# A change to a kernel

A Trainium2 kernel in Tile for eight cores. Each change is traced through the code before it is run; then its result is given, and at the end why.

## The inputs

From the reference program:

~~~python
kernel_name = 'mk_adj_resnorm_d2_adj_256_fabafa'
def setup_float32(seed: int = 0):
    np.random.seed(seed)
    _w = jnp.asarray
    def _rec_inputs():
        import jax
        import jax.numpy as jnp
        _gk = jax.random.key(0)
        x = -0.0002928 + 1 * jax.random.normal(jax.random.fold_in(_gk, 1), (16, 1024, 256), jnp.float32)
        _a = jax.random.bernoulli(jax.random.fold_in(_gk, 2), 0.03125, (1024, 1024))
        _a = jnp.logical_or(_a, jnp.swapaxes(_a, -1, -2))
        _a = jnp.logical_or(_a, jnp.eye(1024, dtype=bool))
        _af = _a.astype(jnp.float32)
        _af = _af * jax.random.uniform(jax.random.fold_in(_gk, 3), (1024, 1024), jnp.float32, 0.05, 5.06092)
        adj = _af
        return x, adj
    x, adj = _rec_inputs()
    def _L0_gnn_setup():
        import jax, jax.numpy as jnp
        import numpy as np
        HEADS = 4
        key = jax.random.key(0)
        k1, k2, k3 = jax.random.split(key, 3)
        B, N, C = (16, 1024, 256)
        x = jax.random.normal(k1, (B, N, C), dtype=jnp.float32)
        para = jnp.ones((1, C, 32, 32), dtype=jnp.float32)
        adj = jax.random.normal(k2, (N, N), dtype=jnp.float32)
        kv_w = jax.random.normal(k3, (C, 2 * C), dtype=jnp.float32) * 0.02
        return {'x': x, 'para': para, 'adj': adj, 'kv_w': kv_w}
    _L0_gnn_all = _L0_gnn_setup()
    _L0_gnn_in = {k: v for k, v in _L0_gnn_all.items() if k in ('para', 'kv_w', )}
    del _L0_gnn_all
    def _L1_gnn_setup():
        import jax, jax.numpy as jnp
        import numpy as np
        EPS = 1e-05
        def _batchnorm(x, gamma, beta):
            mu = jnp.mean(x, axis=0)
            var = jnp.var(x, axis=0)
            return (x - mu) * jax.lax.rsqrt(var + EPS) * gamma + beta
        key = jax.random.key(0)
        ks = jax.random.split(key, 4)
        b, n, d, h, o = (32, 2048, 256, 512, 256)
        features = jax.random.normal(ks[0], (b, n, d), dtype=jnp.float32)
        A = jax.random.uniform(ks[1], (n, n), dtype=jnp.float32)
        lim1 = float(np.sqrt(6.0 / (d + h)))
        W1 = jax.random.uniform(ks[2], (h, d), minval=-lim1, maxval=lim1, dtype=jnp.float32)
        b1 = jnp.zeros((h,), jnp.float32)
        lim2 = float(np.sqrt(6.0 / (h + o)))
        W2 = jax.random.uniform(ks[3], (o, h), minval=-lim2, maxval=lim2, dtype=jnp.float32)
        b2 = jnp.zeros((o,), jnp.float32)
        g1 = jnp.ones((h,), jnp.float32)
        be1 = jnp.zeros((h,), jnp.float32)
        g2 = jnp.ones((o,), jnp.float32)
        be2 = jnp.zeros((o,), jnp.float32)
        return {'features': features, 'A': A, 'W1': W1, 'b1': b1, 'g1': g1, 'be1': be1, 'W2': W2, 'b2': b2, 'g2': g2, 'be2': be2}
    _L1_gnn_all = _L1_gnn_setup()
    _L1_gnn_in = {k: v for k, v in _L1_gnn_all.items() if k in ('W1', 'b1', 'g1', 'be1', 'W2', 'b2', 'g2', 'be2', )}
    del _L1_gnn_all
    return {
        "x": x,
        "adj": adj,
        "L0_gnn_para": _L0_gnn_in["para"],
        "L0_gnn_kv_w": _L0_gnn_in["kv_w"],
        "L1_gnn_W1": _L1_gnn_in["W1"],
        "L1_gnn_b1": _L1_gnn_in["b1"],
        "L1_gnn_g1": _L1_gnn_in["g1"],
        "L1_gnn_be1": _L1_gnn_in["be1"],
        "L1_gnn_W2": _L1_gnn_in["W2"],
        "L1_gnn_b2": _L1_gnn_in["b2"],
        "L1_gnn_g2": _L1_gnn_in["g2"],
        "L1_gnn_be2": _L1_gnn_in["be2"],
    }
def setup_inputs():
    return {k: jnp.asarray(v).astype(jnp.bfloat16) for k, v in setup_float32(0).items()}
~~~

## The kernel

This version passes the check below. Parts that the changes do not touch are left out, as marked.

~~~python
# ... lines 1 to 5 stand in the diff
    PhysicalAddress,
    get_dma_mask_from_physical,
    logical_to_physical_core_id,
)
from concourse.masks import make_identity
NODE = TRN2_NUM_CORES_PER_NODE
BF = mybir.dt.bfloat16
F32 = mybir.dt.float32
ACT = mybir.ActivationFunctionType
ALU = mybir.AluOpType
AX = mybir.AxisListType
B = 2
N = 1024
C = 256
T = 8
H = 4
# ... lines 22 to 28 stand in the diff
    return {"x": (("core_a", "core_b", "hbm"), None, None)}
def kernel(tc, ins, outs):
# ... lines 31 to 41 stand in the diff
        nc.vector.memset(eps_t[:], EPS)
        x1 = keep.tile([128, B, T, C], BF, name="x1")
        W1T = keep.tile([128, 2, HID], BF, name="W1T")
        W2T = keep.tile([128, 4, C], BF, name="W2T")
        g1 = keep.tile([128, 4], BF, name="g1")
        be1 = keep.tile([128, 4], BF, name="be1")
        g2 = keep.tile([128, 2], BF, name="g2")
# ... lines 49 to 55 stand in the diff
            AT = ep.tile([128, T, N], BF, name="AT")
            para = ep.tile([128, 2, N], BF, name="para")
            kvw = ep.tile([128, 2, 2 * C], BF, name="kvw")
            kT = ep.tile([128, B, 2, N], BF, name="kT")
# ... lines 60 to 70 stand in the diff
            av = adj_d.rearrange("(t p) m -> p t m", p=128)
# ... lines 72 to 81 stand in the diff
                )
            nc.sync.dma_start_transpose(out=W1T[:], in_=ins["L1_gnn_W1"][:, :])
            nc.sync.dma_start_transpose(out=W2T[:], in_=ins["L1_gnn_W2"][:, :])
            nc.sync.dma_start(out=g1[:], in_=ins["L1_gnn_g1"].rearrange("(k p) -> p k", p=128))
            nc.sync.dma_start(out=be1[:], in_=ins["L1_gnn_be1"].rearrange("(k p) -> p k", p=128))
            nc.sync.dma_start(out=g2[:], in_=ins["L1_gnn_g2"].rearrange("(k p) -> p k", p=128))
# ... lines 88 to 343 stand in the diff
            nc.vector.memset(trip[:], float(B * N))
            for i in range(nt):
                nc.vector.bn_aggr(mv[:, i, :], st[:, i, :, :])
            nc.vector.tensor_copy(trip[:, :, 1], mv[:, :, 0])
            nc.vector.tensor_scalar(out=trip[:, :, 2], in0=mv[:, :, 1], scalar1=float(B * N), scalar2=None, op0=ALU.mult)
            slots = keep.tile([128, 8, nt, 3], F32, name=f"slots{name}")
            with tc.collective(replica_groups=[list(range(8))], shared_outs=[slots[:]], sems=1) as cc:
                inc = cc.remote_dma_broadcast_einops(
                    slots[:].rearrange("p r n k -> p r (n k)"), trip[:].rearrange("p n k -> p (n k)"),
                    remote_sem=cc.sems[0], repeat="R p f -> S p R f",
                )
                cc.wait_inc(cc.sems[0], inc, acquire=[slots[:]])
            gm = keep.tile([128, nt, 2], F32, name=f"gm{name}")
            for i in range(nt):
                nc.vector.bn_aggr(gm[:, i, :], slots[:, :, i, :])
            return gm
        def scale_shift(gm, g, be, nt, name):
            sd = keep.tile([128, nt], F32, name=f"sd{name}")
            nc.scalar.activation(out=sd[:], in_=gm[:, :, 1], func=ACT.Sqrt, bias=eps_t[:, 0:1])
            nc.vector.reciprocal(sd[:], sd[:])
            s = keep.tile([128, nt], F32, name=f"s{name}")
            t = keep.tile([128, nt], F32, name=f"t{name}")
            nc.vector.tensor_tensor(out=s[:], in0=sd[:], in1=g[:], op=ALU.mult)
            nc.vector.tensor_tensor(out=t[:], in0=gm[:, :, 0], in1=s[:], op=ALU.mult)
            nc.vector.tensor_tensor(out=t[:], in0=be[:], in1=t[:], op=ALU.subtract)
            return s, t
        gm1 = exchange(st1[:], 4, 2 * B, "a")
        s1, t1 = scale_shift(gm1, g1, be1, 4, "a")
        with tc.sbuf_pool(name="late", bufs=1) as lp, tc.sbuf_pool(name="lw", bufs=3) as lw:
            parts = [lp.tile([128, 8, PT_, C], BF, name=f"part{i}") for i in range(PIECES)]
            hr = lp.tile([128, 4, B, N], BF, name="hr")
            oraw = lp.tile([128, 2, B * N], BF, name="oraw")
            yT = lp.tile([128, 2, B * N], BF, name="yT")
            fin = [lp.tile([128, PT_, C], BF, name=f"fin{i}") for i in range(PIECES)]
            st2 = lp.tile([128, 2, 4, 6], F32, name="st2")
            hv = hraw[:].rearrange("p h b n -> p h (b n)")
            hrv = hr[:].rearrange("p h b n -> p h (b n)")
            for ch in range(4):
                sl = slice(ch * 512, (ch + 1) * 512)
                for ht in range(4):
                    if ht < 2:
                        nc.scalar.activation(
                            out=hrv[:, ht, sl], in_=hv[:, ht, sl], func=ACT.Relu, scale=s1[:, ht : ht + 1],
                            bias=t1[:, ht : ht + 1],
                        )
                    else:
                        tmp = lw.tile([128, 512], BF, name="tmp")
                        nc.vector.tensor_scalar(
                            out=tmp[:], in0=hv[:, ht, sl], scalar1=s1[:, ht : ht + 1], scalar2=t1[:, ht : ht + 1],
                            op0=ALU.mult, op1=ALU.add,
                        )
                        nc.vector.tensor_scalar(out=hrv[:, ht, sl], in0=tmp[:], scalar1=0.0, scalar2=None, op0=ALU.max)
                for ot in range(2):
                    ps = misc()
                    for k in range(4):
                        nc.tensor.matmul(
                            ps[:], lhsT=W2T[:, k, ot * 128 : (ot + 1) * 128], rhs=hrv[:, k, sl],
                            start=(k == 0), stop=(k == 3),
                        )
                    nc.vector.bn_stats(st2[:, ot, ch, :], ps[:])
                    nc.scalar.copy(out=oraw[:, ot, sl], in_=ps[:])
            gm2 = exchange(st2[:], 2, 4, "b")
            s2, t2 = scale_shift(gm2, g2, be2, 2, "b")
            x1v = x1[:].rearrange("p b t c -> p (b t) c")
            with tc.collective(
                replica_groups=[list(range(8))], shared_outs=[p[:] for p in parts], sems=PIECES
            ) as cc:
                for pc in range(PIECES):
                    sl = slice(pc * 512, (pc + 1) * 512)
                    for ot in range(2):
                        nc.vector.tensor_scalar(
                            out=yT[:, ot, sl], in0=oraw[:, ot, sl], scalar1=s2[:, ot : ot + 1],
                            scalar2=t2[:, ot : ot + 1], op0=ALU.mult, op1=ALU.add,
                        )
                    ps2 = [misc((128, 2, C)) for _ in range(2)]
                    s6 = lw.tile([128, PT_, 6], F32, name="s6l")
                    mv = lw.tile([128, PT_, 2], F32, name="mvl")
                    for i in range(PT_):
                        tt = pc * PT_ + i
                        p = ps2[i // 2][:, i % 2, :]
                        nc.tensor.matmul(p, lhsT=ident[:], rhs=x1v[:, tt, :], start=(i % 2 == 0), stop=False)
                        for ot in range(2):
                            nc.tensor.matmul(
                                ps2[i // 2][:, i % 2, ot * 128 : (ot + 1) * 128],
                                lhsT=yT[:, ot, tt * 128 : (tt + 1) * 128], rhs=ident[:], start=False,
                                stop=(i % 2 == 1 and ot == 1),
                            )
                    for i in range(PT_):
                        nc.vector.bn_stats(s6[:, i, :], ps2[i // 2][:, i % 2, :])
                        nc.vector.bn_aggr(mv[:, i, :], s6[:, i, :])
                    sd = lw.tile([128, PT_], F32, name="sdl")
                    nm = lw.tile([128, PT_], F32, name="nml")
                    nc.scalar.activation(out=sd[:], in_=mv[:, :, 1], func=ACT.Sqrt, bias=eps_t[:, 0:1])
                    nc.vector.reciprocal(sd[:], sd[:])
                    nc.vector.scalar_tensor_tensor(
                        out=nm[:], in0=mv[:, :, 0], scalar=-1.0, in1=sd[:], op0=ALU.mult, op1=ALU.mult
                    )
                    for i in range(PT_):
                        p = ps2[i // 2][:, i % 2, :]
                        nc.scalar.activation(
                            out=fin[pc][:, i, :], in_=p, func=ACT.Identity, scale=sd[:, i : i + 1], bias=nm[:, i : i + 1]
                        )
                for arm in tc.SwitchCoreId([mybir.EngineType.Pool], n=2 * NODE):
# ... lines 447 to 453 left out
                    dst = logical_to_physical_core_id(lg - rank, arm.node_id_4, trn_type="TRN2")
                    mask = get_dma_mask_from_physical(arm.pa.phys, dst)
                    pa = PhysicalAddress.from_phys(dst)
                    for i in range(PIECES):
                        cc.remote_dma_fused(
                            [
                                remote_transfer(
                                    dst_ids=[DstId(rid=pa.rid, pnc=pa.pnc)], dma_engine_mask=mask,
                                    remote_sem=cc.sems[i].sem, src=fin[i][:], dst=parts[i][:, rank, :, :],
# ... lines 463 to 467 left out
            with tc.If(pid == 0):
                k = 0
                for i in range(PIECES):
                    for r in range(8):
                        src = fin[i][:] if r == 0 else parts[i][:, r, :, :]
                        eng = nc.sync if k % 2 == 0 else nc.scalar
                        k += 1
                        eng.dma_start(out=ov[:, r, i * PT_ : (i + 1) * PT_, :], in_=src)
def recv_total(arm):
    lg0 = arm.logical % NODE - arm.logical % 8
    dst = logical_to_physical_core_id(lg0, arm.node_id_4, trn_type="TRN2")
    total = 0
    for r in range(1, 8):
        src = logical_to_physical_core_id(lg0 + r, arm.node_id_4, trn_type="TRN2")
        total += bin(get_dma_mask_from_physical(src, dst)).count("1")
    return total
~~~

## The check

Each version is built for the chip and then run in the instruction-level simulator with its race detector on. The run must end, and the outputs must be finite and agree with the reference within bounds. A version can fail by a data race, a semaphore race, a deadlock, NaN or inf, wrong values, a read of memory that it has not written, or a refusal by the build. The simulator fills memory that was never written with NaN and refuses most reads of bytes that still belong to an earlier tile. Tile gives a tile its slot at its first write; tiles of one tag take their slots in the order in which the code first writes them, while other ready work may be reordered; a deadlock over slots is found when the kernel is built.

## Change 1, to the kernel above

~~~diff
--- before.py
+++ after.py
@@ -1,5 +1,5 @@
 import numpy as np
-from concourse import bass, mybir
+from concourse import dve_ops, mybir
 from concourse.kernels.custom_comms.operand import DstId, remote_transfer
 from concourse.libnrt import (
     TRN2_NUM_CORES_PER_NODE,
@@ -22,7 +22,8 @@
 HD = 64
 HID = 512
 EPS = 1e-5
-SM_SCALE = 2.0 * (1.0 + 1e-6) / (np.sqrt(HD) + 1e-6)
+FMAX = 3.4028234e38
+SM_SCALE = 1.0 * (1.0 + 1e-6) / (np.sqrt(HD) + 1e-6)
 PIECES = 4
 PT_ = B * T // PIECES
 def input_shard_spec():
@@ -31,11 +32,16 @@
     nc = tc.nc
     out = outs[0]
     x_d, adj_d = ins["x"], ins["adj"]
+    ET = mybir.EngineType
     with tc.sbuf_pool(name="keep", bufs=1) as keep, tc.psum_pool(name="psx", bufs=2) as psx, tc.psum_pool(
         name="pso", bufs=1
     ) as pso, tc.psum_pool(name="psm", bufs=2) as psm:
         def misc(shape=(128, 512), dt=F32):
             return psm.tile(list(shape), dt, name="misc")
+        def xtile():
+            return psx.tile([128, 2, 512], F32, name="X")
+        def otile():
+            return pso.tile([128, 2, 4, 128], F32, name="O")
         ident = keep.tile([128, 128], BF, name="ident")
         make_identity(nc, ident[:])
         eps_t = keep.tile([128, 1], F32, name="eps_t")
@@ -49,7 +55,7 @@
         be2 = keep.tile([128, 2], BF, name="be2")
         hraw = keep.tile([128, 4, B, N], BF, name="hraw")
         st1 = keep.tile([128, 4, 2 * B, 6], F32, name="st1")
-        with tc.sbuf_pool(name="early", bufs=1) as ep, tc.sbuf_pool(name="work", bufs=3) as wp:
+        with tc.sbuf_pool(name="early", bufs=1) as ep, tc.sbuf_pool(name="work", bufs=2) as wp:
             xs = ep.tile([128, B, T, C], BF, name="xs")
             xT = ep.tile([128, B, 2, N], BF, name="xT")
             adj = ep.tile([128, T, N], BF, name="adj")
@@ -60,11 +66,10 @@
             qT = ep.tile([128, B, 2, N], BF, name="qT")
             va = ep.tile([128, B, T, H, HD + 1], BF, name="va")
             att = ep.tile([128, B, T, C], BF, name="att")
-            yy = ep.tile([128, B, T, C], BF, name="yy")
             fs = ep.tile([128, B, T, C], BF, name="fs")
             aggT = ep.tile([128, B, 2, N], BF, name="aggT")
             drow = ep.tile([128, N], F32, name="drow")
-            rec = ep.tile([128, B, H, T], F32, name="rec")
+            rec = ep.tile([128, B, 2, 2, 2, 4], F32, name="rec")
             nc.sync.dma_start_transpose(out=xT[:, 0, :, :], in_=x_d[0, :, :])
             nc.scalar.dma_start(out=kvw[:], in_=ins["L0_gnn_kv_w"].rearrange("(k p) o -> p k o", p=128))
             nc.scalar.dma_start(out=xs[:, 0, :, :], in_=x_d[0, :, :].rearrange("(t p) c -> p t c", p=128))
@@ -72,10 +77,10 @@
             for i in range(4):
                 nc.sync.dma_start(out=adj[:, 2 * i : 2 * i + 2, :], in_=av[:, 2 * i : 2 * i + 2, :])
             nc.sync.dma_start_transpose(out=xT[:, 1, :, :], in_=x_d[1, :, :])
-            nc.scalar.dma_start(out=xs[:, 1, :, :], in_=x_d[1, :, :].rearrange("(t p) c -> p t c", p=128))
-            nc.scalar.dma_start(
+            nc.sync.dma_start(
                 out=para[:], in_=ins["L0_gnn_para"].rearrange("a (k p) h w -> p (a k) (h w)", p=128)
             )
+            nc.sync.dma_start(out=xs[:, 1, :, :], in_=x_d[1, :, :].rearrange("(t p) c -> p t c", p=128))
             for i in range(4):
                 nc.sync.dma_start_transpose(
                     out=AT[:, :, i * 256 : (i + 1) * 256], in_=adj_d[i * 256 : (i + 1) * 256, :]
@@ -88,256 +93,340 @@
             nc.sync.dma_start(out=be2[:], in_=ins["L1_gnn_be2"].rearrange("(k p) -> p k", p=128))
             invc = ep.tile([128, 128], BF, name="invc")
             nc.vector.memset(invc[:], 1.0 / C)
+            invh = ep.tile([128, 128], BF, name="invh")
+            nc.vector.memset(invh[:], 0.5 / C)
             onec = ep.tile([128, 1], BF, name="onec")
             nc.vector.memset(onec[:], 1.0)
+            warm = fs[:, 0, 0:2, :].rearrange("p t c -> p (t c)")
+            nc.gpsimd.memset(warm, 0.0)
+            mhalf = ep.tile([128, T], F32, name="mhalf")
+            nc.vector.memset(mhalf[:], -0.5)
+            ones_f = ep.tile([128, 128], F32, name="ones_f")
+            nc.gpsimd.memset(ones_f[:], 1.0)
             nc.gpsimd.memset(va[:, :, :, :, HD : HD + 1], 1.0)
             cn = ep.tile([128, B, T], F32, name="cn")
             ncn = ep.tile([128, B, T], F32, name="ncn")
-            crow, chalf, W = {}, {}, {}
-            def channel_mean(b):
-                crow[b] = wp.tile([128, N], F32, name="crow", bufs=1)
-                chalf[b] = wp.tile([128, N], F32, name="chalf", bufs=1)
-                for hf in range(2):
-                    ps = misc()
+            crow, W = {}, {}
+            def mm(out_ap, lhsT, rhs, start, stop):
+                nc.tensor.matmul(out_ap, lhsT=lhsT, rhs=rhs, start=start, stop=stop)
+            def rowmean(ps, b, w):
+                for hf in range(2):
                     for k in range(2):
-                        nc.tensor.matmul(
-                            ps[:], lhsT=invc[:], rhs=xT[:, b, k, hf * 512 : (hf + 1) * 512],
-                            start=(k == 0), stop=(k == 1),
-                        )
-                    sl = slice(hf * 512, (hf + 1) * 512)
-                    nc.scalar.copy(out=crow[b][:, sl], in_=ps[:])
-                    nc.vector.tensor_scalar(out=chalf[b][:, sl], in0=ps[:], scalar1=0.5, scalar2=None, op0=ALU.mult)
+                        mm(ps[:, hf, :], w[:], xT[:, b, k, hf * 512 : (hf + 1) * 512], k == 0, k == 1)
+            def colmean(b, neg):
                 pc = misc()
                 for t in range(T):
                     for k in range(2):
-                        nc.tensor.matmul(
-                            pc[:, t : t + 1], lhsT=xT[:, b, k, t * 128 : (t + 1) * 128], rhs=invc[:, 0:1],
-                            start=(t == 0 and k == 0), stop=(t == T - 1 and k == 1),
+                        mm(
+                            pc[:, t : t + 1], xT[:, b, k, t * 128 : (t + 1) * 128], invc[:, 0:1],
+                            t == 0 and k == 0, t == T - 1 and k == 1,
                         )
                 nc.vector.tensor_copy(cn[:, b, :], pc[:, 0:T])
-                nc.vector.tensor_scalar(out=ncn[:, b, :], in0=pc[:, 0:T], scalar1=-1.0, scalar2=None, op0=ALU.mult)
-            def w_tile(b, t, abs_on_act, mult_on_pool):
+                nc.vector.tensor_scalar(out=ncn[:, b, :], in0=pc[:, 0:T], scalar1=neg, scalar2=None, op0=ALU.mult)
+            def q_evac(b, ct, hf, ps_ap):
+                sl = slice(hf * 512, (hf + 1) * 512)
+                nc.vector.custom_op(
+                    dve_ops.TENSOR_MUL_SAT, out=qT[:, b, ct, sl], in0=ps_ap, in1=para[:, ct, sl], s0=FMAX, s1=0.0
+                )
+            def kT_mm(ps_ap, b, hp, hf):
+                for k in range(2):
+                    mm(ps_ap, kvw[:, k, hp * 128 : (hp + 1) * 128], xT[:, b, k, hf * 512 : (hf + 1) * 512], k == 0, k == 1)
+            def v_piece(b, t2):
+                ps = misc((128, 2, C))
+                for i in range(2):
+                    for k in range(2):
+                        mm(
+                            ps[:, i, :], xT[:, b, k, (2 * t2 + i) * 128 : (2 * t2 + i + 1) * 128],
+                            kvw[:, k, C : 2 * C], i == 0 and k == 0, i == 1 and k == 1,
+                        )
+                nc.vector.tensor_copy(
+                    va[:, b, 2 * t2 : 2 * t2 + 2, :, 0:HD], ps[:].rearrange("p t (h d) -> p t h d", h=H)
+                )
+            def kT_piece(b, hp, hf):
+                ps = misc()
+                kT_mm(ps[:], b, hp, hf)
+                nc.vector.tensor_copy(kT[:, b, hp, hf * 512 : (hf + 1) * 512], ps[:])
+            def w0_tile(t, abs_on_act):
                 sg = wp.tile([128, N], BF, name="sg")
-                u = wp.tile([128, N], F32, name="u", bufs=2)
-                W[b, t] = wp.tile([128, N], BF, name="W", bufs=12)
+                u = wp.tile([128, N], F32, name="u")
+                W[0, t] = wp.tile([128, N], BF, name="W", bufs=9)
                 if abs_on_act:
-                    nc.scalar.activation(out=u[:], in_=crow[b][:], func=ACT.Abs, bias=ncn[:, b, t : t + 1])
+                    nc.scalar.activation(out=u[:], in_=crow[0][:], func=ACT.Abs, bias=ncn[:, 0, t : t + 1])
                     nc.scalar.activation(out=sg[:], in_=u[:], func=ACT.Sigmoid, scale=-1.0)
                 else:
                     nc.vector.scalar_tensor_tensor(
-                        out=u[:], in0=crow[b][:], scalar=cn[:, b, t : t + 1], in1=chalf[b][:],
+                        out=u[:], in0=crow[0][:], scalar=cn[:, 0, t : t + 1],
+                        in1=chalf0[:].rearrange("p h n -> p (h n)"), op0=ALU.min, op1=ALU.subtract,
+                    )
+                    nc.scalar.activation(out=sg[:], in_=u[:], func=ACT.Sigmoid, scale=2.0, bias=ncn[:, 0, t : t + 1])
+                nc.vector.tensor_tensor(out=W[0, t][:], in0=sg[:], in1=adj[:, t, :], op=ALU.mult)
+            U1 = {}
+            def u1_tile(t, on_pool):
+                if on_pool:
+                    u = wp.tile([128, N], F32, name="up")
+                    nc.gpsimd.tensor_scalar(
+                        out=u[:], in0=crow[1][:], scalar1=cn[:, 1, t : t + 1], scalar2=2.0, op0=ALU.min, op1=ALU.mult
+                    )
+                    nc.gpsimd.tensor_tensor(out=u[:], in0=u[:], in1=crow[1][:], op=ALU.subtract)
+                    U1[t] = (u, 0.5)
+                else:
+                    u = wp.tile([128, N], F32, name="u")
+                    nc.vector.scalar_tensor_tensor(
+                        out=u[:], in0=crow[1][:], scalar=cn[:, 1, t : t + 1], in1=chalf1[:],
                         op0=ALU.min, op1=ALU.subtract,
                     )
-                    nc.scalar.activation(out=sg[:], in_=u[:], func=ACT.Sigmoid, scale=2.0, bias=ncn[:, b, t : t + 1])
-                eng = nc.gpsimd if mult_on_pool else nc.vector
-                eng.tensor_tensor(out=W[b, t][:], in0=sg[:], in1=adj[:, t, :], op=ALU.mult)
-            def kv(b):
-                for hp in range(2):
-                    for hf in range(2):
-                        ps = misc()
-                        for k in range(2):
-                            nc.tensor.matmul(
-                                ps[:], lhsT=kvw[:, k, hp * 128 : (hp + 1) * 128],
-                                rhs=xT[:, b, k, hf * 512 : (hf + 1) * 512], start=(k == 0), stop=(k == 1),
-                            )
-                        nc.any.tensor_copy(kT[:, b, hp, hf * 512 : (hf + 1) * 512], ps[:])
-                for t2 in range(4):
-                    ps = misc((128, 2, C))
-                    for i in range(2):
-                        for k in range(2):
-                            nc.tensor.matmul(
-                                ps[:, i, :], lhsT=xT[:, b, k, (2 * t2 + i) * 128 : (2 * t2 + i + 1) * 128],
-                                rhs=kvw[:, k, C : 2 * C], start=(i == 0 and k == 0), stop=(i == 1 and k == 1),
-                            )
-                    nc.any.tensor_copy(
-                        va[:, b, 2 * t2 : 2 * t2 + 2, :, 0:HD],
-                        ps[:].rearrange("p t (h d) -> p t h d", h=H),
-                    )
-            def q_evac(b, ct, hf, ps_ap):
-                sl = slice(hf * 512, (hf + 1) * 512)
-                qr = wp.tile([128, 512], BF, name="qr")
-                nc.vector.tensor_tensor(out=qr[:], in0=ps_ap, in1=para[:, ct, sl], op=ALU.mult)
-                nc.vector.tensor_scalar(out=qT[:, b, ct, sl], in0=qr[:], scalar1=0.0, scalar2=None, op0=ALU.max)
-            channel_mean(0)
-            for t in range(T):
-                w_tile(0, t, abs_on_act=(t % 2 == 0), mult_on_pool=(t in (2, 5)))
-            gx = [psx.tile([128, 2, 512], F32, name="X") for _ in range(2)]
-            for t in range(T):
-                for ct in range(2):
-                    for hf in range(2):
-                        nc.tensor.matmul(
-                            gx[ct][:, hf, :], lhsT=xs[:, 0, t, ct * 128 : (ct + 1) * 128],
-                            rhs=W[0, t][:, hf * 512 : (hf + 1) * 512], start=(t == 0), stop=(t == T - 1),
-                        )
-            kv(0)
-            for ct in range(2):
-                for hf in range(2):
-                    q_evac(0, ct, hf, gx[ct][:, hf, :])
-            channel_mean(1)
-            for t in range(T):
-                w_tile(1, t, abs_on_act=False, mult_on_pool=(t % 2 == 1))
+                    U1[t] = (u, 1.0)
+            def w1_tile(t):
+                u, sc = U1[t]
+                th = wp.tile([128, N], F32, name="th")
+                nc.scalar.activation(out=th[:], in_=u[:], func=ACT.Tanh, scale=sc, bias=ncn[:, 1, t : t + 1])
+                W[1, t] = wp.tile([128, N], BF, name="W", bufs=9)
+                nc.vector.scalar_tensor_tensor(
+                    out=W[1, t][:], in0=th[:], scalar=1.0, in1=adj[:, t, :], op0=ALU.add, op1=ALU.mult
+                )
             deg = ep.tile([128, T], F32, name="deg")
             dinv = ep.tile([128, T], F32, name="dinv")
             dg = ep.tile([128, T], F32, name="dg")
-            mhalf = ep.tile([128, T], F32, name="mhalf")
-            nc.vector.memset(mhalf[:], -0.5)
-            ones_f = ep.tile([128, 128], F32, name="ones_f")
-            nc.vector.memset(ones_f[:], 1.0)
-            def degrees():
-                pd = misc()
-                for t in range(T):
-                    for k in range(T):
-                        nc.tensor.matmul(
-                            pd[:, t : t + 1], lhsT=adj[:, k, t * 128 : (t + 1) * 128], rhs=onec[:],
-                            start=(t == 0 and k == 0), stop=False,
-                        )
-                    for k in range(T):
-                        nc.tensor.matmul(
-                            pd[:, t : t + 1], lhsT=AT[:, k, t * 128 : (t + 1) * 128], rhs=onec[:],
-                            start=False, stop=(t == T - 1 and k == T - 1),
-                        )
+            rsum = ep.tile([128, T], F32, name="rsum")
+            def rowsums():
                 for t in range(T):
                     junk = wp.tile([128, 128], BF, name="junk")
                     nc.vector.scalar_tensor_tensor(
                         out=junk[:], in0=adj[:, t, t * 128 : (t + 1) * 128], scalar=1.0, in1=ident[:],
                         op0=ALU.mult, op1=ALU.mult, accum_out=dg[:, t : t + 1],
                     )
-                nc.vector.scalar_tensor_tensor(
-                    out=deg[:], in0=pd[:, 0:T], scalar=1.0, in1=dg[:], op0=ALU.add, op1=ALU.subtract
-                )
-                nc.gpsimd.tensor_tensor(out=dinv[:], in0=deg[:], in1=mhalf[:], op=ALU.pow)
                 for t in range(T):
                     blk = AT[:, t, t * 128 : (t + 1) * 128]
                     nc.gpsimd.tensor_tensor(out=blk, in0=blk, in1=ident[:], op=ALU.add)
+            def degrees():
+                pd = misc()
+                for t in range(T):
+                    for k in range(T):
+                        mm(pd[:, t : t + 1], adj[:, k, t * 128 : (t + 1) * 128], onec[:], t == 0 and k == 0, False)
+                    for k in range(T):
+                        mm(pd[:, t : t + 1], AT[:, k, t * 128 : (t + 1) * 128], onec[:], False, t == T - 1 and k == T - 1)
+                    yield 400
+                nc.vector.tensor_tensor(out=deg[:], in0=pd[:, 0:T], in1=dg[:], op=ALU.subtract)
+                nc.gpsimd.tensor_tensor(out=dinv[:], in0=deg[:], in1=mhalf[:], op=ALU.pow)
+            def drows():
                 for hf in range(2):
                     pr = misc()
                     for i in range(4):
                         t = hf * 4 + i
                         dd = wp.tile([128, 128], F32, name="dd")
-                        nc.gpsimd.tensor_scalar(out=dd[:], in0=ident[:], scalar1=dinv[:, t : t + 1], scalar2=None, op0=ALU.mult)
-                        nc.tensor.matmul(
-                            pr[:, i * 128 : (i + 1) * 128], lhsT=ones_f[:], rhs=dd[:], start=(i == 0), stop=(i == 3)
-                        )
+                        nc.gpsimd.tensor_scalar(
+                            out=dd[:], in0=ident[:], scalar1=dinv[:, t : t + 1], scalar2=None, op0=ALU.mult
+                        )
+                        mm(pr[:, i * 128 : (i + 1) * 128], ones_f[:], dd[:], i == 0, i == 3)
+                        yield 250
                     nc.vector.tensor_copy(drow[:, hf * 512 : (hf + 1) * 512], pr[:])
             def g1_piece(ct, hf):
                 ps = misc()
                 for t in range(T):
-                    nc.tensor.matmul(
-                        ps[:], lhsT=xs[:, 1, t, ct * 128 : (ct + 1) * 128],
-                        rhs=W[1, t][:, hf * 512 : (hf + 1) * 512], start=(t == 0), stop=(t == T - 1),
-                    )
+                    mm(ps[:], xs[:, 1, t, ct * 128 : (ct + 1) * 128], W[1, t][:, hf * 512 : (hf + 1) * 512], t == 0, t == T - 1)
+                    if t % 2 == 1:
+                        yield 432
                 q_evac(1, ct, hf, ps[:])
+            def agg_mm(ps_ap, b, dt, nh, m0, m1):
+                for mt in range(m0, m1):
+                    mm(
+                        ps_ap, fs[:, b, mt, dt * 128 : (dt + 1) * 128], AT[:, mt, nh * 512 : (nh + 1) * 512],
+                        mt == 0, mt == T - 1,
+                    )
+            def agg_evac(b, dt, nh, ps_ap):
+                sl = slice(nh * 512, (nh + 1) * 512)
+                nc.vector.tensor_tensor(out=aggT[:, b, dt, sl], in0=ps_ap, in1=drow[:, sl], op=ALU.mult)
             def agg_piece(b, dt, nh):
                 ps = misc()
-                for mt in range(T):
-                    nc.tensor.matmul(
-                        ps[:], lhsT=fs[:, b, mt, dt * 128 : (dt + 1) * 128],
-                        rhs=AT[:, mt, nh * 512 : (nh + 1) * 512], start=(mt == 0), stop=(mt == T - 1),
-                    )
-                sl = slice(nh * 512, (nh + 1) * 512)
-                nc.vector.tensor_tensor(out=aggT[:, b, dt, sl], in0=ps[:], in1=drow[:, sl], op=ALU.mult)
+                for m in range(0, T, 2):
+                    agg_mm(ps[:], b, dt, nh, m, m + 2)
+                    yield 432
+                agg_evac(b, dt, nh, ps[:])
+            def h_mm(ps_ap, b, ht, nh):
+                for k in range(2):
+                    mm(ps_ap, W1T[:, k, ht * 128 : (ht + 1) * 128], aggT[:, b, k, nh * 512 : (nh + 1) * 512], k == 0, k == 1)
             def h_piece(b, ht, nh):
                 ps = misc()
-                for k in range(2):
-                    nc.tensor.matmul(
-                        ps[:], lhsT=W1T[:, k, ht * 128 : (ht + 1) * 128],
-                        rhs=aggT[:, b, k, nh * 512 : (nh + 1) * 512], start=(k == 0), stop=(k == 1),
-                    )
+                h_mm(ps[:], b, ht, nh)
                 nc.vector.bn_stats(st1[:, ht, b * 2 + nh, :], ps[:])
-                if b == 0:
-                    nc.vector.tensor_copy(hraw[:, ht, b, nh * 512 : (nh + 1) * 512], ps[:])
-                else:
-                    nc.scalar.copy(out=hraw[:, ht, b, nh * 512 : (nh + 1) * 512], in_=ps[:])
+                nc.vector.tensor_copy(hraw[:, ht, b, nh * 512 : (nh + 1) * 512], ps[:])
+                yield 432
             def ln1(b, nh, last):
                 ts4 = slice(nh * 4, nh * 4 + 4)
                 eng = nc.vector if last else nc.gpsimd
-                eng.tensor_tensor(out=yy[:, b, ts4, :], in0=att[:, b, ts4, :], in1=xs[:, b, ts4, :], op=ALU.add)
+                eng.tensor_tensor(out=att[:, b, ts4, :], in0=att[:, b, ts4, :], in1=xs[:, b, ts4, :], op=ALU.add)
                 s6 = wp.tile([128, 4, 6], F32, name="s6")
                 mv = wp.tile([128, 4, 2], F32, name="mv")
                 for i in range(4):
-                    nc.vector.bn_stats(s6[:, i, :], yy[:, b, nh * 4 + i, :])
+                    nc.vector.bn_stats(s6[:, i, :], att[:, b, nh * 4 + i, :])
                 for i in range(4):
                     nc.vector.bn_aggr(mv[:, i, :], s6[:, i, :])
                 rs = wp.tile([128, 4], F32, name="rs")
-                nm = wp.tile([128, 4], F32, name="nm")
-                ve = wp.tile([128, 4], F32, name="ve")
-                nc.vector.tensor_scalar(out=ve[:], in0=mv[:, :, 1], scalar1=EPS, scalar2=None, op0=ALU.add)
-                nc.gpsimd.tensor_tensor(out=rs[:], in0=ve[:], in1=mhalf[:, 0:4], op=ALU.pow)
+                if last:
+                    nc.scalar.activation(out=rs[:], in_=mv[:, :, 1], func=ACT.Sqrt, bias=eps_t[:, 0:1])
+                    nc.vector.reciprocal(rs[:], rs[:])
+                else:
+                    ve = wp.tile([128, 4], F32, name="ve")
+                    nc.vector.tensor_scalar(out=ve[:], in0=mv[:, :, 1], scalar1=EPS, scalar2=None, op0=ALU.add)
+                    nc.gpsimd.tensor_tensor(out=rs[:], in0=ve[:], in1=mhalf[:, 0:4], op=ALU.pow)
                 rd = wp.tile([128, 4], F32, name="rd")
                 nc.vector.tensor_tensor(out=rd[:], in0=rs[:], in1=dinv[:, ts4], op=ALU.mult)
-                for i in range(4):
-                    t = nh * 4 + i
-                    nc.vector.tensor_scalar(
-                        out=fs[:, b, t, :], in0=yy[:, b, t, :], scalar1=mv[:, i, 0:1], scalar2=rd[:, i : i + 1],
-                        op0=ALU.subtract, op1=ALU.mult,
-                    )
-                for i in range(4):
-                    t = nh * 4 + i
-                    nc.vector.tensor_scalar(
-                        out=x1[:, b, t, :], in0=yy[:, b, t, :], scalar1=mv[:, i, 0:1], scalar2=rs[:, i : i + 1],
-                        op0=ALU.subtract, op1=ALU.mult,
-                    )
-            back = []
-            def pull(k=1):
-                for _ in range(k):
-                    if back:
-                        back.pop(0)()
-            def attention_group(b, nh, hp, every):
-                o = [pso.tile([128, 4, 128], F32, name=f"O{j}") for j in range(2)]
-                for mt in range(T):
-                    X = psx.tile([128, 2, 512], F32, name="X")
-                    for j in range(2):
-                        pj = slice(j * 64, (j + 1) * 64)
-                        nc.tensor.matmul(
-                            X[:, j, :], lhsT=kT[pj, b, hp, mt * 128 : (mt + 1) * 128],
-                            rhs=qT[pj, b, hp, nh * 512 : (nh + 1) * 512], start=True, stop=True,
-                        )
-                    P = wp.tile([128, 2, 512], BF, name="P", bufs=5)
-                    nc.scalar.activation(out=P[:], in_=X[:], func=ACT.Exp, scale=SM_SCALE)
-                    for j in range(2):
-                        for nt in range(4):
-                            nc.tensor.matmul(
-                                o[j][:, nt, 0 : HD + 1], lhsT=P[:, j, nt * 128 : (nt + 1) * 128],
-                                rhs=va[:, b, mt, 2 * hp + j, :], start=(mt == 0 and nt == 0),
-                                stop=(mt == T - 1 and nt == 3),
+                for dst, sc, e in ((fs, rd, nc.vector), (x1, rs, nc.vector if last else nc.gpsimd)):
+                    for i in range(4):
+                        t = nh * 4 + i
+                        e.tensor_scalar(
+                            out=dst[:, b, t, :], in0=att[:, b, t, :], scalar1=mv[:, i, 0:1], scalar2=sc[:, i : i + 1],
+                            op0=ALU.subtract, op1=ALU.mult,
+                        )
+            units = [(b, nh, hp, mt) for b in range(B) for nh in range(2) for hp in range(2) for mt in range(T)]
+            NU = len(units)
+            Xs, Ps, Os = {}, {}, {}
+            def S(u):
+                b, nh, hp, mt = units[u]
+                Xs[u] = xtile()
+                for j in range(2):
+                    pj = slice(j * 64, (j + 1) * 64)
+                    mm(
+                        Xs[u][:, j, :], kT[pj, b, hp, mt * 128 : (mt + 1) * 128],
+                        qT[pj, b, hp, nh * 512 : (nh + 1) * 512], True, True,
+                    )
+            def EXP(u):
+                Ps[u] = wp.tile([128, 2, 512], BF, name="P", bufs=5)
+                nc.scalar.activation(
+                    out=Ps[u][:], in_=Xs.pop(u)[:], func=ACT.Exp, scale=SM_SCALE * (2.0 if units[u][0] == 0 else 1.0)
+                )
+            def PV(u):
+                b, nh, hp, mt = units[u]
+                if mt == 0:
+                    Os[0] = otile()
+                o, P = Os[0], Ps.pop(u)
+                for j in range(2):
+                    for nt in range(4):
+                        mm(
+                            o[:, j, nt, 0 : HD + 1], P[:, j, nt * 128 : (nt + 1) * 128], va[:, b, mt, 2 * hp + j, :],
+                            mt == 0 and nt == 0, mt == T - 1 and nt == 3,
+                        )
+                if mt == T - 1:
+                    r = rec[:, b, nh, hp, :, :]
+                    nc.vector.reciprocal(r, o[:, :, :, HD])
+                    nc.vector.tensor_tensor(
+                        out=att[:, b, nh * 4 : nh * 4 + 4, hp * 128 : (hp + 1) * 128].rearrange(
+                            "p t (j d) -> p j t d", j=2
+                        ),
+                        in0=o[:, :, :, 0:HD], in1=r.unsqueeze(3).broadcast_to([128, 2, 4, HD]), op=ALU.mult,
+                    )
+                    if hp == 1:
+                        ln1(b, nh, last=(b == 1 and nh == 1))
+            def once(f, *a):
+                def g():
+                    cost = f(*a)
+                    yield cost or 450
+                return g()
+            with tc.manual_schedule(engines={ET.PE, ET.Activation}):
+                wps = misc()
+                for i in range(8):
+                    mm(wps[:], warm[:, 0:128], warm, i == 0, i == 7)
+                colmean(0, -1.0)
+                c0 = xtile()
+                rowmean(c0, 0, invc)
+                crow[0] = wp.tile([128, N], F32, name="crow")
+                nc.scalar.copy(out=crow[0][:, 0:512], in_=c0[:, 0, :])
+                nc.vector.tensor_copy(crow[0][:, 512:1024], c0[:, 1, :])
+                chalf0 = xtile()
+                rowmean(chalf0, 0, invh)
+                for t in range(T):
+                    w0_tile(t, abs_on_act=t in (0, 3, 6))
+                ko = [xtile() for _ in range(1)]
+                for hf in range(2):
+                    kT_mm(ko[0][:, hf, :], 0, 0, hf)
+                nc.vector.tensor_copy(kT[:, 0, 0, :], ko[0][:].rearrange("p h n -> p (h n)"))
+                gm_ = [misc() for _ in range(2)]
+                go = otile()
+                acc = {(0, 0): gm_[0][:], (0, 1): gm_[1][:]}
+                for hf in range(2):
+                    acc[1, hf] = go[:, hf, :, :].rearrange("p a b -> p (a b)")
+                for t in range(T):
+                    for ct in range(2):
+                        for hf in range(2):
+                            mm(
+                                acc[ct, hf], xs[:, 0, t, ct * 128 : (ct + 1) * 128],
+                                W[0, t][:, hf * 512 : (hf + 1) * 512], t == 0, t == T - 1,
                             )
-                    if (mt % every) == every - 1:
-                        pull()
-                for j in range(2):
-                    h = 2 * hp + j
-                    r = rec[:, b, h, nh * 4 : nh * 4 + 4]
-                    nc.vector.reciprocal(r, o[j][:, :, HD])
-                    nc.vector.tensor_tensor(
-                        out=att[:, b, nh * 4 : nh * 4 + 4, h * HD : (h + 1) * HD], in0=o[j][:, :, 0:HD],
-                        in1=r.unsqueeze(2).broadcast_to([128, 4, HD]), op=ALU.mult,
-                    )
-            back.append(lambda: kv(1))
-            back.append(degrees)
-            for ct in range(2):
-                for hf in range(2):
-                    back.append(lambda ct=ct, hf=hf: g1_piece(ct, hf))
-            for nh in range(2):
-                for hp in range(2):
-                    attention_group(0, nh, hp, 2)
-                ln1(0, nh, last=False)
-            while back:
-                pull()
-            for nh in range(2):
-                for dt in range(2):
-                    back.append(lambda dt=dt, nh=nh: agg_piece(0, dt, nh))
-                for ht in range(4):
-                    back.append(lambda ht=ht, nh=nh: h_piece(0, ht, nh))
-            for nh in range(2):
-                for hp in range(2):
-                    attention_group(1, nh, hp, 2)
-                ln1(1, nh, last=True)
-            while back:
-                pull()
-            for nh in range(2):
-                for dt in range(2):
-                    agg_piece(1, dt, nh)
-                for ht in range(4):
-                    h_piece(1, ht, nh)
+                    if t == 3:
+                        k1_ = xtile()
+                        for hf in range(2):
+                            kT_mm(k1_[:, hf, :], 0, 1, hf)
+                        nc.vector.tensor_copy(kT[:, 0, 1, :], k1_[:].rearrange("p h n -> p (h n)"))
+                    if t == 6:
+                        c1 = xtile()
+                        rowmean(c1, 1, invc)
+                        crow[1] = wp.tile([128, N], F32, name="crow")
+                        nc.scalar.copy(out=crow[1][:], in_=c1[:].rearrange("p h n -> p (h n)"))
+                q_evac(0, 0, 0, acc[0, 0])
+                q_evac(0, 0, 1, acc[0, 1])
+                q_evac(0, 1, 0, acc[1, 0])
+                q_evac(0, 1, 1, acc[1, 1])
+                S(0)
+                S(1)
+                colmean(1, -0.5)
+                chalf1 = wp.tile([128, N], F32, name="chalf", bufs=1)
+                nc.gpsimd.tensor_scalar(out=chalf1[:], in0=crow[1][:], scalar1=0.5, scalar2=None, op0=ALU.mult)
+                rowsums()
+                bg = []
+                for t2 in range(4):
+                    bg.append((0, 2 * t2, once(v_piece, 0, t2)))
+                for hf in range(2):
+                    bg.append((0, 29, once(kT_piece, 1, 0, hf)))
+                for t2 in range(4):
+                    bg.append((0, 29, once(v_piece, 1, t2)))
+                bg.append((10, 29, degrees()))
+                for hf in range(2):
+                    bg.append((10, 29, once(kT_piece, 1, 1, hf)))
+                bg.append((16, 29, drows()))
+                for hf in range(2):
+                    bg.append((22, 29, g1_piece(0, hf)))
+                for hf in range(2):
+                    bg.append((22, 37, g1_piece(1, hf)))
+                for nh in range(2):
+                    for dt in range(2):
+                        bg.append((39, NU, agg_piece(0, dt, nh)))
+                    for ht in range(4):
+                        bg.append((39, NU, h_piece(0, ht, nh)))
+                budget = 0.0
+                for u in range(NU + 1):
+                    if u < NU:
+                        EXP(u)
+                    if u + 2 < NU:
+                        S(u + 2)
+                    if u <= 14 and u % 2 == 0:
+                        u1_tile(u // 2, on_pool=(u // 2) in (1, 3, 6))
+                    if 4 <= u <= 18 and u % 2 == 0:
+                        w1_tile((u - 4) // 2)
+                    budget = min(budget + 430, 900)
+                    while bg and (bg[0][1] <= u or (budget > 0 and bg[0][0] <= u)):
+                        try:
+                            budget -= next(bg[0][2])
+                        except StopIteration:
+                            bg.pop(0)
+                    if u >= 1:
+                        PV(u - 1)
+                while bg:
+                    for _ in bg[0][2]:
+                        pass
+                    bg.pop(0)
+                for nh in range(2):
+                    ag = xtile()
+                    for dt in range(2):
+                        agg_mm(ag[:, dt, :], 1, dt, nh, 0, T)
+                        agg_evac(1, dt, nh, ag[:, dt, :])
+                for nh in range(2):
+                    for h2 in range(2):
+                        hp_ = xtile()
+                        for i in range(2):
+                            ht = 2 * h2 + i
+                            h_mm(hp_[:, i, :], 1, ht, nh)
+                            nc.vector.bn_stats(st1[:, ht, 2 + nh, :], hp_[:, i, :])
+                            nc.scalar.copy(out=hraw[:, ht, 1, nh * 512 : (nh + 1) * 512], in_=hp_[:, i, :])
         def exchange(st, nt, chunks, name):
             trip = keep.tile([128, nt, 3], F32, name=f"trip{name}")
             mv = keep.tile([128, nt, 2], F32, name=f"mv{name}")
~~~

### Trace

1. Hunks in order.
- Imports: `bass` goes, `dve_ops` comes. `FMAX` is added and `SM_SCALE` is halved.
- PSUM helpers `xtile` (tag X) and `otile` (tag O).
- Pool "work" goes to bufs=2, `yy` is dropped, and `rec` is reshaped.
- DMA issue: `para` and `xs[:,1]` move to sync.
- Front end: `invh`, `warm`, `w0_tile`, `u1_tile`/`w1_tile` (tags u, up, th, W with 9 slots), fused `q_evac`.
- Degrees: `rowsums`, `degrees` and `drows`, the last two now generators. `ln1` works in place in `att`.
- Attention becomes `S`/`EXP`/`PV` over 64 units, with a budgeted list `bg`, all under `manual_schedule` for PE and Activation.

2. PSUM space. X is 2×512 fp32 = 2 banks, times 2 slots = 4. O is 2×4×128 fp32 = 2 banks, 1 slot. misc is 1 bank, 2 slots. The total is 8, and the Trainium skill (PSUM) gives 8 banks per partition. It fits.

3. SBUF space in bytes per partition.
- keep: 256+32+8192+2048+2048+128+16384+384 = 29472, and about 992 for the two exchanges, = 30464.
- early: seven 8192 tiles (57344), adj and AT 32768, para 4096, kvw 2048, va 8320, drow 4096, rec/invc/invh 768, ones_f 512, small tiles 320, = 110272.
- work: sg 4096, u 8192, W 18432, up 8192, th 8192, crow 8192, chalf 4096, P 10240, junk and dd 1536, small 448, = 71616.

The sum is 212352 against about 208 KiB (the Trainium skill, SBUF). It fits by about 500 bytes.

4. Slots of X before the loop. First writes run c0, chalf0, ko[0], k1_, c1, S(0), S(1). ko[0] takes c0's slot after the two crow copies. k1_ at t=3 needs either ko[0] copied out or chalf0 released, the latter when `w0_tile(7)` is done on the vector engine. Does that wait on later PE work? It needs crow[0], cn, sg, u, adj and W[0,7], the eighth of 9 W slots. None depends on the t=3 matmuls. c1 needs two of chalf0, ko[0] and k1_ released. No cycle.

5. misc and O before the loop. wps, pc, gm_[0], gm_[1] use two slots in turn; the pc of `colmean(1, -0.5)` needs the first `q_evac`, which comes earlier. `go` holds O until `q_evac(0, 1, 1)`, and `PV(0)` follows. Each `acc[ct, hf]` is one whole bank, so `t == 0` as start clears no neighbour.

6. Arithmetic of batch 1. The vector path gives u = min(crow,c) − crow/2, and tanh(u − c/2) = tanh(−|d|/2). The Pool path gives 2·min − crow with scale 0.5: the same. `(th + 1) * adj` is twice sigmoid(−|d|)·adj, and `EXP` uses factor 1 for b=1 and 2 for b=0, matching the earlier `SM_SCALE`. The old `deg` added 1.0; the new one does not, but `rowsums()` is called before `degrees` and adds `ident` to the AT diagonal blocks that `degrees` sums. The 1 is kept.

7. Slots of u, up and th. u serves t = 0, 2, 4, 5, 7. t=4 at u=8 needs t=0 consumed, at `w1_tile(0)`, u=4. t=7 at u=14 needs t=4 consumed at u=12. up serves 1, 3, 6; t=6 at u=12 needs t=1 consumed at u=6. W[1,t] takes the ninth slot and then slots freed by the g0 matmuls. No stall in a cycle.

8. S/EXP/PV order. S(2) follows EXP(0), which frees an X slot; P has 5 slots and PV lags by one. `v_piece(0, t2)` has deadline 2·t2, and PV(u−1) reads va at u−1, so it is emitted in time. For batch 1, S(32) is emitted at u=30, after the deadline-29 items; S(40) at u=38, after `g1_piece(1, hf)` with deadline 37.

9. Other consumer of a `bg` product: `ln1` reads `nc.vector.tensor_tensor(out=rd[:], in0=rs[:], in1=dinv[:, ts4], op=ALU.mult)`. The only writer of dinv is the tail of `degrees`, after its eight yields: `nc.gpsimd.tensor_tensor(out=dinv[:], ...)`. The first `ln1` comes from `PV(15)` (b=0, nh=0, hp=1, mt=7), emitted at u=16. Has `degrees` reached its tail by then? Its entry is `(10, 29, degrees())`, so nothing forces it before u=29; only the budget drives it.

10. Budget by hand, with `budget = min(budget + 430, 900)`.
- u=0: 430, `v_piece(0,0)` costs 450, giving −20; the forced second `next` ends it.
- u=1: 410, v1 gives −40. u=2: 390, v1 popped, v2 gives −60. u=3: v3 gives −80.
- u=4, 5: the two kT pieces of (1,0), −100 and −120.
- u=6 to 9: the four v pieces of batch 1, −140, −160, −180, −200.
- u=10: 230, `degrees` starts, first yield of 400 gives −170.
- u=11: −140. u=12: −110. u=13: −80. u=14: −50. u=15: −20 (sixth yield).
- u=16: 410, seventh yield gives 10; 10 > 0, so the eighth yield gives −390. The while stops: 29 <= 16 is false and the budget is negative.
- Still u=16: `PV(15)` runs and emits `ln1(0, 0)`.
- u=17: 40 > 0, the next `next` runs the tail and emits deg and dinv.

11. Consequence. The read of `dinv[:, 0:4]` stands in the code before the first write of dinv. No earlier memset touches dinv: it is only `ep.tile([128, T], F32, name="dinv")`. Dependencies come from access history in program order, so the later write can be ordered only after this read; it cannot feed it. As a tile gets its slot at first write, the read meets a tile with no slot, or bytes that hold NaN. rd then feeds `fs[:, 0, 0:4, :]`, hence the aggregation of batch 0. This is fixed by Python control flow and does not depend on timing.

12. Remaining places. `ln1(0, 1)` comes at u=32, after dinv. drow is written by u=29, before agg at 39. `warm` is memset before its matmul reads fs. `rsum` is never accessed. The meaning of `TENSOR_MUL_SAT` with s0=FMAX and s1=0 is not printed; a clamp to [0, FMAX] would equal the former multiply and relu. The Trainium skill does not say more. chalf0 is the only PSUM input of its vector instruction, which the rule of one PSUM input allows.

13. Weighing. Space, slots, bank use and algebra close. The one certain fault is the read of dinv at u=16, one iteration before its only write at u=17, on every schedule. NaN downstream would only follow from it. The forecast is a failure by a read of memory never written.

Verdict before the run: it reads memory that it has not written, or goes out of bounds (chance of passing: 4 in 100).

### Result

The version read memory that it had not written, or went out of bounds.

~~~text
concourse.bass_interp.WorkerFailure: Worker process crashed during simulation: 1 (exit code 1), 2 (exit code 1), 3 (exit code 1), 4 (exit code 1), 5 (exit code 1), 6 (exit code 1), 7 (exit code 1), 8 (exit code 1)
Worker 1 raised RuntimeError: Attempt to read data for sbuf tensor dinv_177 (id: 39) accessed memory that's uninitialized
(The other workers' errors are in this exception's `raised`, and on stderr.)
~~~

## Trying a fix

Steps 9 to 11 found this fault: the uninitialized `dinv_177` of the message is `dinv`, read by `ln1(0, 0)` at u=16, before the tail of `degrees` at u=17. A repair must finish that generator before `PV(15)`; its deadline of 29 is too late and must become 16.

~~~diff
--- before.py
+++ after.py
@@ -380,5 +380,5 @@
                 for t2 in range(4):
                     bg.append((0, 29, once(v_piece, 1, t2)))
-                bg.append((10, 29, degrees()))
+                bg.append((10, 16, degrees()))
                 for hf in range(2):
                     bg.append((10, 29, once(kT_piece, 1, 1, hf)))
~~~

At u=16 `degrees` heads `bg`, so the deadline forces its eighth yield and its tail before `PV(15)` emits `ln1(0, 0)`. The budget stays at -390, and the later deadlines of 29 and 37 still hold. No tile or slot is added, so the 212352 bytes and 8 banks stand. The remaining risk is a fault that the crash hid, such as the values given by `TENSOR_MUL_SAT`, or an order between engines. Chance of passing: 86 in 100.

The patched version passed the check.

The run confirms that with the deadline 16 the write of `dinv` is emitted before `ln1(0, 0)` reads it, and that nothing the crash hid fails the check; the patched version was not run on a chip. The patch cures the fault. The deadline need not be exactly 16, as the words before the run have it: `degrees` heads `bg` from u=10, so an earlier deadline would also put the write before the read. The patch gives up only the budget's freedom to leave the tail of `degrees` to u=17. The printed code shows no other place to mend.

## Why change 1 failed

The code itself decides the case: the budget loop can place a read before the only write of its data, and an order taken from the accesses as the code makes them cannot turn that read into a reader of the later write.

Before the change, `degrees` was one closure in `back`, run whole by the second `pull()` of the first `attention_group`. That stood well ahead of `ln1(0, 0, last=False)`. The change made it a generator, whose tail can be left for a later iteration.

A chip would be harmed too (not run). `rd` would be formed from whatever bytes lay there and scale `fs[:, 0, 0:4, :]`, which the aggregation of batch 0 reads.

The trace in hindsight. The forecast was right, and by the right cause. Steps 9 and 10 decided it: the read in `ln1` was set against the tail of `degrees`, and the budget was run by hand. Both hold on a recount.

Step 11 left two ways open for the read; the message settles on uninitialized bytes. Step 12 left `TENSOR_MUL_SAT` undecided, as its definition is not printed. The patch does not touch it, and the patched version passes in the simulator.

To carry over. When a change spreads straight-line work over a generator drained by a budget, list what its tail writes, find the earliest reader, and run the budget by hand to see that the tail is out before that reader is emitted. Either the budget or a deadline may bring it out, and a deadline acts only once its entry heads the list.
